# A change to a kernel

A Trainium2 kernel in raw Bass. Each change is traced through the code before it is run; then its result is given, and at the end why.

## The inputs

From the reference program:

~~~python
kernel_name = 'mk_conv_attn_hybrid_d2_conv_nchw128_r2_bd0cf8'
~~~

The reference program's inputs, by name, type and shape:

~~~text
x: float32 [16, 64, 56, 56]
L0_conv_w2: float32 [64, 64, 1, 3]
L0_conv_p6w: float32 [1, 64, 7, 1]
L0_conv_w7: float32 [64, 1, 1, 5]
L0_conv_w8: float32 [64, 1, 5, 5]
L0_conv_p9w: float32 [1, 1, 7, 64]
L1_attn_mask: bool [4, 2048]
L1_attn_wq_w: float32 [1024, 64]
L1_attn_wq_b: float32 [1024]
L1_attn_wk_w: float32 [1024, 64]
L1_attn_wk_b: float32 [1024]
L1_attn_wv_w: float32 [1024, 64]
L1_attn_wv_b: float32 [1024]
L1_attn_dense_w: float32 [64, 1024]
L1_attn_dense_b: float32 [64]
L1_ffn_gate_w: float32 [32, 64]
L1_ffn_gate_b: float32 [32]
L1_ffn_weight1: float32 [32, 65, 256]
L1_ffn_weight2: float32 [32, 257, 64]
~~~

## The kernel

This version passes the check below. Parts that the changes do not touch are left out, as marked.

~~~python
import math
import concourse.bass as bass
from concourse import mybir
from contextlib import ExitStack
F32, F16, BF16 = mybir.dt.float32, mybir.dt.float16, mybir.dt.bfloat16
ALU = mybir.AluOpType
ACT = mybir.ActivationFunctionType
AX = mybir.AxisListType
P = 128
IMAGES, C, H, W = 16, 64, 56, 56
S = H * W
PAIRS = IMAGES // 2
HEADS = 16
FEAT = HEADS * C
NCHUNK = FEAT // P
ROWS = 8
PIX = ROWS * W
NPIX = S // PIX
TILES = (S + P - 1) // P
LAST = S - (TILES - 1) * P
GROUP = 2 * PIX // P
GROUPS = [(g, min(GROUP, TILES - g)) for g in range(0, TILES, GROUP)]
NG = len(GROUPS)
SUB = PIX // 2
COLGROUP = 8
STEPS = 2 * NPIX
EXPERTS, HIDDEN = 32, 256
PADH, PITCH = H + 8, W + 6
GSIZE = 4 + PADH * PITCH + 8
PADH2, PADW2 = H + 6, W + 4
SPLIT = PITCH // 2
COLS = SPLIT + 6
HALFP = 2 * H
COLGROUPS = [(g, min(COLGROUP, COLS - g)) for g in range(0, COLS, COLGROUP)]
STRIP = 32
TURN = STRIP // 2
# ... lines 37 to 43 stand in the diff
YT_TILES = [None, None, 0, 1]
SUM_TILES = [None, None, 1, 5]
STD_TILES = [None, None, 6, 10]
SCALE_TILES = [None, None, 8, 12]
SPLIT_TILES = [None, 0, 9, 13]
UTS_TILES = [None, 2, 12, 18]
DIAGONALS = 8
HALVES = (slice(0, C), slice(C, P))
CORR_SCALE = -1.0 / math.sqrt(S * 7 * C)
FIRST_TAPS = TAPS[:25 - DIAGONALS] + TAPS[25:]
# ... lines 54 to 60 stand in the diff
FRONT_SLOTS = {SLOTS + 1 + n: n for n in range(NPIX)}
LN2_SLOTS = {27: 0, 43: 1, 59: 2, 67: 3}
ALL_SLOTS = 68
BACK = 4
LN_EPS, GN_EPS, DEN_EPS = 1e-5, 1e-5, 1e-5
CONV_PARTS = [((2 * g * ROWS, (2 * g + 1) * ROWS), ROWS) for g in range(NG - 1)]
CONV_PARTS += [((H - ROWS, H - ROWS // 2), ROWS // 2)]
def slot_of_step(j, lag):
    return j >= lag and (j - lag) % 4 == 0 and (j - lag) // 4 < STEPS
def tile_rows(t):
    return LAST if t == TILES - 1 else P
class Signal:
    def __init__(self, sem, per_pair, setup=0, unit=1):
        self.sem, self.per, self.setup, self.unit = sem, per_pair, setup, unit
    def first(self, n):
        return self.sem, n * self.unit
    def at(self, pair, n):
        return self.sem, pair * (self.per * self.unit) + (self.setup + n) * self.unit
    def after(self, n):
        return self.sem, (self.setup + PAIRS * self.per + n) * self.unit
def program(nc, x, w2, p6w, w7, w8, p9w, wq_w, wq_b, wk_w, wk_b, wv_w, wv_b, dense_w, dense_b,
            gate_w, gate_b, weight1, weight2, ident_c, avg_c, cst_c, cs_c,
            out, t_keep, w_keep, o_keep):
    ctx = ExitStack()
    with ctx:
        ctx.enter_context(nc.allow_non_contiguous_dma(reason="small weights"))
        def sb(name, shape, dtype=F32):
            return ctx.enter_context(nc.sbuf_tensor(name, shape, dtype))
        def signal(name, per_pair=0, setup=0, unit=1):
            return Signal(ctx.enter_context(nc.semaphore(name)), per_pair, setup, unit)
        arena = sb("arena", [P, S + GSIZE + PADH2 * PADW2])
        X = arena[:, 0:S]
        G = arena[:, S:S + GSIZE]
        def g_window(row, col, rows):
            at = 4 + row * PITCH + col
            return G[:, at:at + rows * PITCH].rearrange("p (h w) -> p h w", w=PITCH)[:, :, 0:W]
        T2 = arena[:, S + GSIZE:].rearrange("p (h w) -> p h w", w=PADW2)
        QSIZE = NCHUNK * PIX
        region = sb("region", [P, COLS * P + 2 * S])
        Q = [region[:, i * QSIZE:(i + 1) * QSIZE].rearrange("p (c n) -> p c n", n=PIX) for i in range(3)]
        UCOL = region[:, 0:COLS * P].rearrange("p (j c) -> p j c", c=P)
        un1 = region[:, 0:TILES * P]
        E = region[:, QSIZE:QSIZE + 2 * FEAT].rearrange("p (b f) -> p b f", b=2)
        AT = [region[:, QSIZE + (2 + i) * FEAT:QSIZE + (3 + i) * FEAT] for i in range(2)]
        KT = region[:, QSIZE + 4 * FEAT:QSIZE + 7 * FEAT].rearrange("p (b f) -> p b f", b=3)
        LG = region[0:C, COLS * P:COLS * P + S]
        WT = region[:, COLS * P:COLS * P + TILES * C].rearrange("p (t e) -> p t e", e=C)
        EW = region[0:C, COLS * P + S:COLS * P + 2 * S]
        Y = sb("Y", [P, S])
        un2 = sb("un2", [P, TILES * P])
        UN = {1: un1.rearrange("p (g c) -> p g c", c=C),
# ... lines 112 to 124 left out
        PRODUCT = [uhl.bitcast(F32)[:, i * 2 * PIX:(i + 1) * 2 * PIX] for i in range(3)]
        EQ = sb("EQ", [P, 2, 2, PIX])
# ... lines 127 to 143 left out
        DS = sb("DS", [P, PIX])
        OS = sb("OS", [P, 2, PIX])
# ... lines 146 to 175 left out
        def pair_uses(last):
            uses = []
            for k in range(KTILES):
# ... lines 179 to 202 left out
        final_uses += [(("add", q, n), "ABC"[(q * NPIX + n) % 3]) for q in range(PAIRS) for n in range(NPIX)]
        spans = {
            "setup": [(k, misc()) for k in ("wk", "wq", "wd", "vd", "w2", "gw")]
            + [("gmean", misc()), ("gvar", misc())] + front_uses() + correlation_uses() + back_uses(False),
            "loop": pair_uses(False), "last": pair_uses(True), "final": final_uses}
        order, base = {}, {}
        count = dict.fromkeys("ABCDE", 0)
        for span, uses in spans.items():
            base[span] = dict(count)
            for key, a in uses:
                count[a] += 1
                order[span, key] = (a, count[a] - base[span][a])
            if span == "loop":
                per_pair = {a: count[a] - base[span][a] for a in "ABCDE"}
                count = {a: base[span][a] + (PAIRS - 1) * per_pair[a] for a in "ABCDE"}
# ... lines 218 to 220 left out
        class Here:
            def __init__(self, span, pair=0):
                self.span, self.pair = span, pair
            def value(self, a, n):
                if self.span == "loop":
                    return self.pair * per_pair[a] + (base["loop"][a] + n)
                return base[self.span][a] + n
            def area(self, key):
                return ps[order[self.span, key][0]]
            def room(self, key):
                a, n = order[self.span, key]
                return emptied_s[a].sem, self.value(a, n - 1 + spare[a])
            def filled(self, key):
                a, n = order[self.span, key]
                return filled_s[a].sem, self.value(a, n)
            def emptied(self, key):
                a, n = order[self.span, key]
                return emptied_s[a].sem, self.value(a, n + spare[a])
            def all_emptied(self, keys):
                return list({order[self.span, k][0]: self.emptied(k) for k in keys}.values())
            def all_before(self, which="ABC"):
                return [(emptied_s[a].sem, self.value(a, spare[a])) for a in which]
            def fill(self, key):
                return filled_s[order[self.span, key][0]].sem, 1
            def empty(self, key):
                return emptied_s[order[self.span, key][0]].sem, 1
# ... lines 247 to 250 left out
        def passed(eng):
            eng.sem_inc(waits_passed.sem, 1)
# ... lines 253 to 262 left out
        product_ready = signal("product_ready", POOL_PIECES, setup=-POOL_PIECES)
        pool_taps = signal("pool_taps", POOL_PIECES, setup=-POOL_PIECES)
# ... lines 265 to 319 left out
        lower, upper = slice(0, C), slice(C, P)
        ew = slice(COLS * P + S, COLS * P + 2 * S)
# ... lines 322 to 329 left out
        def _(sp):
# ... lines 331 to 335 left out
            for i in range(2):
                half = slice(i * C, (i + 1) * C)
# ... lines 338 to 347 left out
            sp.dma_start(X, x_v[0:P, :]).then_inc(x_loaded.sem, 16)
# ... lines 349 to 353 left out
            def pair_of_images(here):
                pair = here.pair
                for w in here.all_before():
                    sp.wait_ge(*w)
                    passed(sp)
                if here.span == "loop":
                    sp.dma_start(X, x_v[bass.ds((pair + 1) * P, P), :]).then_inc(x_loaded.sem, 16)
# ... lines 361 to 363 left out
                passed(sp)
                if here.span == "loop":
# ... lines 366 to 368 left out
            with sp.Fori(0, PAIRS - 1) as pair:
                pair_of_images(Here("loop", pair))
# ... lines 371 to 393 left out
            last_load(4)
            for w in end.all_emptied([("eo", 0), ("eo", 1)]):
                sp.wait_ge(*w)
            sp.dma_start(o_keep, EO).then_inc(o_stored.sem, 16)
            sp.wait_ge(*o_stored.after(1))
            sp.wait_ge(*od_zeroed.after(1))
            o_v = o_keep.rearrange("(q i) e o -> i e q o", i=2)
            for first, half in ((0, C), (2, 0), (4, C), (6, 0)):
                for i in range(2):
                    at, qs = half + i * EXPERTS, slice(first, first + 2)
                    sp.dma_start(OD[at:at + EXPERTS, qs, i * C:(i + 1) * C],
                                 o_v[i][:, qs]).then_inc(od_loaded.sem, 16)
            for k in range(PAIRS):
                b, n = last_buffer(k)
                q = LAST_ORDER[k]
                for w in end.all_emptied([("add", k, n) for n in range(NPIX)]):
                    sp.wait_ge(*w)
                sp.dma_start(out_v[q * P:(q + 1) * P, :], LT[b]).then_inc(last_out[b].sem, 16)
                if 2 <= k < PAIRS - BACK + 1:
                    last, turns = last_buffer(k - 1)
                    sp.wait_ge(*last_out[last].after(turns))
                    last_load(k - 1 + BACK)
            for b in range(1 + BACK):
                sp.wait_ge(*last_out[b].after(sum(last_buffer(k)[0] == b for k in range(PAIRS))))
        @block.gpsimd
        def _(pool):
            pool.memset(W2B, 0.0)
            pool.memset(GWB, 0.0)
            pool.memset(SEL[:, :, :, :, :], 0.0)
            pool.memset(NEG1[:, :], -1.0)
            pool.memset(NEGH[:, :], -0.5)
            pool.memset(BD[:, :, :], 0.0)
            pool.memset(ST[:, :, :, :], 1.0).then_inc(zeroed.sem, 1)
            pool.memset(arena[:, S:], 0.0)
            pool.memset(small[:, 2 * FEAT:], 0.0)
            for u in (region, un2):
                pool.memset(u[:, (TILES - 1) * P:TILES * P], 0.0)
            pool.memset(PT[:, :, :], 1.0).then_inc(zeroed.sem, 1)
            pool.wait_ge(*loaded.first(1))
            def deviations(sums, std, pair, g, turn):
                pool.wait_ge(*sums.at(pair, g + 1))
                passed(pool)
                pool.tensor_scalar(ST[:, g % 2, 2, :], ST[:, g % 2, 1, :], 1.0 / C, LN_EPS, ALU.mult, ALU.add)\
                    .then_inc(variance.sem, 1)
                pool.wait_ge(*turn)
                pool.tensor_tensor(out=ST[:, g % 2, 3, :], in0=ST[:, g % 2, 2, :], op=ALU.pow,
                                   in1=NEGH[:, 0:1].broadcast_to([P, 2 * GROUP])).then_inc(std.sem, 1)
            def group_norm(here):
                pool.wait_ge(*here.emptied("gvar"))
                pool.tensor_tensor(out=MV[:, 7:8], in0=MV[:, 6:7], in1=NEGH[:, 0:1], op=ALU.pow)\
# ... lines 444 to 449 stand in the diff
                        pool.wait_ge(*un1_ready.at(pair, t // GROUP + 1))
                    if k >= 3:
                        pool.wait_ge(*products_done(k - 3, here))
                    r = tile_rows(t)
                    pool.tensor_tensor(
                        out=UA[0:r, k % 3], op=ALU.mult,
                        in0=UN[1][0:r, 2 * t + i:2 * t + i + 1, :].broadcast_to([r, 2, C]),
                        in1=CS[0:r, t, :].unsqueeze(2).broadcast_to([r, 2, C]),
                    ).then_inc(ua_ready.sem, 1)
                    if k in STD_TILES:
# ... lines 460 to 473 stand in the diff
                        pool.wait_ge(*here.filled(("rb", s - 2, 3)))
                    passed(pool)
                    parts = RS3[:, s % 2]
                    pool.tensor_copy(parts, RR[:, 1]).then_inc(gstep.sem, 1)
                    pool.wait_ge(*gstep.at(pair, 3 * s + 1))
                    pool.tensor_tensor(out=RR[:, 2], in0=RR[:, 1], in1=parts,
                                       op=ALU.subtract).then_inc(gstep.sem, 1)
                    pool.wait_ge(*gstep.at(pair, 3 * s + 2))
                    passed(pool)
                    pool.tensor_copy(parts[32:64], RR[32:64, 2])
                    pool.tensor_copy(parts[64:96], RR[64:96, 2]).then_inc(gstep.sem, 1)
                    pool.wait_ge(*gstep.at(pair, 3 * s + 3))
                    pool.tensor_tensor(out=parts[64:96], in0=RR[64:96, 2], in1=parts[64:96],
                                       op=ALU.subtract).then_inc(split_ready.sem, 1)
                    pool.wait_ge(*split_ready.at(pair, s + 1))
                    passed(pool)
# ... lines 490 to 497 stand in the diff
                for g in range(2) if here.span == "loop" else ():
                    deviations(ln1_sums, ln1_std, pair + 1, g, variance.at(pair, 3 + NG + g))
            group_norm(Here("setup"))
            for g in range(2):
                deviations(ln1_sums, ln1_std, 0, g, variance.first(g + 1))
            with pool.Fori(0, PAIRS - 1) as pair:
                pair_of_images(Here("loop", pair))
            pair_of_images(Here("last", PAIRS - 1))
            pool.wait_ge(*Here("last").emptied("pool_turned"))
            pool.memset(OD, 0.0).then_inc(od_zeroed.sem, 1)
        @block.scalar
        def _(act):
            act.wait_ge(*zeroed.first(1))
            act.wait_ge(*loaded.first(1))
            def front(here, chunks):
                for n in chunks:
                    key = ("t2", n)
                    act.wait_ge(*here.filled(key))
                    act.activation(T2[:, 3 + n * ROWS:3 + (n + 1) * ROWS, 2:2 + W],
                                   here.area(key)[:, 0:PIX].rearrange("p (h w) -> p h w", w=W),
                                   ACT.Copy).then_inc(*here.empty(key))
            def tokens(here, which, g):
                key, (t, m) = ({1: "yt", 2: "yt2"}[which], g), GROUPS[g]
                act.wait_ge(*here.filled(key))
                src = here.area(key)[:, 0:m * P].rearrange("p (t c) -> p t c", c=P)
                full = m if g < NG - 1 else m - 1
                ins = act.activation(UT[which][:, t:t + full, :], src[:, 0:full], ACT.Copy)
                if full < m:
                    ins = act.activation(UT[which][0:LAST, t + full, :], src[0:LAST, full], ACT.Copy)
                ins.then_inc(*here.empty(key))
            def high_part(pair, g):
                t, m = GROUPS[g]
                act.wait_ge(*un1_ready.at(pair, g + 1))
                act.activation(UHL[:, 2 * t:2 * t + 2 * m, 0, :], UN[1][:, 2 * t:2 * t + 2 * m, :], ACT.Copy)\
                    .then_inc(u_high.sem, 1)
            def split_tokens(here, g):
                for i in range(2):
                    key, (t, m) = ("uts", i, g), GROUPS[g]
                    n = min(S - t * P, m * P)
                    act.wait_ge(*here.filled(key))
                    act.activation(UTS[i][:, t * P:t * P + n], here.area(key)[:, 0:512].bitcast(F16)[:, 0:n],
                                   ACT.Copy).then_inc(*here.empty(key))
            def routing_weights(here):
                for g in range(2):
                    key, m = ("wt", g), (16 if g == 0 else TILES - 16)
                    act.wait_ge(*here.filled(key))
                    src = here.area(key)[:, 0:m * C].rearrange("p (t e) -> p t e", e=C)
                    full = m if g == 0 else m - 1
                    ins = act.activation(WT[:, 16 * g:16 * g + full, :], src[:, 0:full], ACT.Copy)
                    if full < m:
                        ins = act.activation(WT[0:LAST, 16 * g + full, :], src[0:LAST, full], ACT.Copy)
                    ins.then_inc(*here.empty(key))
            def columns(here):
                for g, (j, m) in enumerate(COLGROUPS):
                    key = ("ucol", g)
                    act.wait_ge(*here.filled(key))
                    act.activation(UCOL[0:HALFP, j:j + m, :],
                                   here.area(key)[0:HALFP, 0:m * P].rearrange("p (j c) -> p j c", c=P),
                                   ACT.Copy).then_inc(*here.empty(key))
            def back(here, pair, routing):
                if routing:
                    shares(here)
                for g in range(2):
                    tokens(here, 1, g)
                if routing:
                    routing_weights(here)
                for g in range(2):
                    high_part(pair, g)
                    if g == 0:
                        split_tokens(here, 0)
            def shares(here):
                act.wait_ge(*lmax_ready.at(here.pair, 1))
                act.activation(EW, LG, ACT.Exp, bias=MX[:, 8:9], accum_out=MX[:, 9:10])\
                    .then_inc(exp_ready.sem, 1)
                act.wait_ge(*l2_ready.at(here.pair, 1))
                act.activation(L2, L2, ACT.Exp, bias=MX[:, 8:9]).then_inc(exp_ready.sem, 1)
            def tap_product(here, pair, m):
                g, k = m % POOL_UNITS, m // POOL_UNITS
                if m == 0:
                    act.wait_ge(*g_ready.at(pair, 1))
                if m >= 3:
                    act.wait_ge(*pool_taps.at(pair, m - 2))
                act.activation(PRODUCT[m % 3].rearrange("p (h w) -> p h w", w=W),
                               g_window(2 * g * ROWS + 2 * (k // 5), 2 * (k % 5) - 4, 2 * ROWS),
                               ACT.Copy, scale=W8C[:, k:k + 1]).then_inc(product_ready.sem, 1)
            def products_out(here, i):
                for b in range(1 + i):
                    key = ("kv", i, b)
                    wide = FEAT // (1 + i)
                    act.wait_ge(*here.filled(key))
                    act.activation(AT[i][:, b * wide:(b + 1) * wide], here.area(key)[:, 0:wide], ACT.Copy)\
                        .then_inc(*here.empty(key))
            def pair_of_images(here):
                pair = here.pair
                for k in range(KTILES):
                    r = tile_rows(k % TILES)
                    act.wait_ge(*here.filled(("kp", k)))
                    act.activation(E[0:r, k % 2], here.area(("kp", k))[0:r, :], ACT.Exp,
                                   bias=NEG1[0:r, 0:1]).then_inc(e_ready.sem, 1)
                    if k in YT_TILES:
                        tokens(here, 1, YT_TILES.index(k))
                    if k in SPLIT_TILES[2:]:
# ... lines 600 to 605 stand in the diff
                for j in range(ALL_SLOTS):
                    if j < SLOTS:
                        key = ("qp", *divmod(j, 4))
                        act.wait_ge(*here.filled(key))
# ... lines 610 to 617 stand in the diff
                        front(here, [FRONT_SLOTS[j]])
                if here.span == "loop":
                    columns(here)
                for g, (t, m) in enumerate(GROUPS):
                    key, n = ("u2", g), min(S - t * P, m * P)
                    act.wait_ge(*here.filled(key))
                    act.activation(U2[:, t * P:t * P + n], here.area(key)[:, 0:n], ACT.Copy)\
                        .then_inc(*here.empty(key))
                for n in range(NPIX):
                    key = ("lg", n)
                    act.wait_ge(*here.filled(key))
                    act.activation(LG[:, n * PIX:(n + 1) * PIX], here.area(key)[0:C, 0:PIX], ACT.Identity,
                                   bias=GBC[:, 0:1]).then_inc(*here.empty(key))
                if here.span == "loop":
                    back(here, pair + 1, True)
                else:
                    shares(here)
                    routing_weights(here)
            start = Here("setup")
            act.wait_ge(*zeroed.first(2))
            front(start, range(NPIX))
            columns(start)
            back(start, 0, False)
            with act.Fori(0, PAIRS - 1) as pair:
                pair_of_images(Here("loop", pair))
            pair_of_images(Here("last", PAIRS - 1))
            end = Here("final")
            act.wait_ge(*end.filled("hid"))
            act.activation(HID, end.area("hid")[:, :].rearrange("p (a e b) -> p a e b", a=2, b=IMAGES),
                           ACT.Gelu).then_inc(*end.empty("hid"))
        @block.vector
        def _(dve):
            links = [0]
            now = [vstep.first]
            def link(ins):
                links[0] += 1
                ins.then_inc(vstep.sem, 1)
                dve.wait_ge(*now[0](links[0]))
            for a in "DE":
                dve.sem_inc(emptied_s[a].sem, 1)
            dve.wait_ge(*zeroed.first(1))
            dve.wait_ge(*loaded.first(1))
            for n, one in (("k", 1.0), ("q", 1.0), ("v", 0.0)):
                w = WNAT[n]
                link(dve.tensor_copy(ST[:, 0, 0, 0:NCHUNK], w[:, :, 0, C - 1]))
                link(dve.tensor_tensor(out=w[:, :, 0, :], in0=w[:, :, 0, :], op=ALU.subtract,
                                       in1=ST[:, 0, 0, 0:NCHUNK].unsqueeze(2).broadcast_to([P, NCHUNK, C])))
                link(dve.tensor_scalar(w[:, :, 0, C - 1], WB[n], one, None, ALU.add))
                dve.tensor_copy(w[:, :, 1, :], w[:, :, 0, :]).then_inc(prepared.sem, 1)
            for k in range(3):
                for i in range(2):
                    half = slice(i * C, (i + 1) * C)
# ... lines 670 to 679 left out
            for m in range(3):
                rows = slice(32 * m, 32 * m + 32)
                for j in range(2):
# ... lines 683 to 685 left out
                    link(dve.tensor_tensor(out=SEL[:, j, m, j, :].rearrange("p (g c h) -> p g c h", g=2, h=2),
                                           in0=rows_of_heads[:, 0, 0:2], in1=rows_of_heads[:, 1, 0:2],
                                           op=ALU.add))
            turns = IDN[:, :].rearrange("p (j a r) -> p j a r", a=2, r=TURN)
            link(dve.tensor_tensor(out=FOLD[:, :].rearrange("p (j r) -> p j r", r=TURN),
                                   in0=turns[:, :, 0], in1=turns[:, :, 1], op=ALU.add))
            link(dve.tensor_tensor(out=BOTH[:, :], in0=IDN[:, 0:C], in1=IDN[:, C:P], op=ALU.add))
# ... lines 693 to 717 left out
            def group_norm(pair, n):
                if n == 0:
                    dve.wait_ge(*x_loaded.at(pair, 1))
                dve.bn_stats(out=BS[:, n, :], in_=X[:, n * PIX:(n + 1) * PIX]).then_inc(stats.sem, 1)
                if n == NPIX - 1:
                    dve.wait_ge(*stats.at(pair, NPIX))
                    passed(dve)
                    dve.bn_aggr(out=MV[:, 0:2], in_=BS[:, :, :]).then_inc(gn_mean.sem, 1)
            def group_norm_variance(here):
# ... lines 727 to 730 left out
                dve.tensor_tensor(out=MV[:, 5:6], in0=MV[:, 4:5], in1=MV[:, 1:2], op=ALU.add)\
                    .then_inc(*here.empty("gmean"))
            def group_norm_spread(here):
                dve.wait_ge(*here.filled("gvar"))
                dve.tensor_scalar(MV[:, 6:7], here.area("gvar")[:, 0:1], GN_EPS, None, ALU.add)\
                    .then_inc(*here.empty("gvar"))
            def group_norm_apply(pair):
                dve.wait_ge(*gn_scale.at(pair, 1))
                dve.tensor_scalar(g_window(4, 0, H), X.rearrange("p (h w) -> p h w", w=W),
                                  MV[:, 2:3], MV[:, 7:8], ALU.subtract, ALU.mult).then_inc(g_ready.sem, 1)
            piece = [0]
            def depthwise(here, pair, count, limit=PIECES):
                first = here.span == "setup"
                end = min(piece[0] + count, FIRST_PIECES if first else limit)
                for m in range(piece[0], end):
                    if first:
                        (which, k), g = FIRST_TAPS[m // NG], m % NG
                        if m >= NG:
                            dve.wait_ge(*taps_done.first(m - NG + 1))
                    elif m < DVE_PIECES:
                        which, k, g = 8, m // (NG - POOL_UNITS), POOL_UNITS + m % (NG - POOL_UNITS)
                        if m >= NG - POOL_UNITS:
                            dve.wait_ge(*taps_done.at(pair, m - (NG - POOL_UNITS) + 1))
                    else:
                        (which, k), g = TAPS[25 + (m - DVE_PIECES) // NG], (m - DVE_PIECES) % NG
                        if m == DVE_PIECES:
                            dve.wait_ge(*pool_taps.at(pair, POOL_PIECES))
                        if m >= DVE_PIECES + NG or g >= POOL_UNITS:
                            dve.wait_ge(*taps_done.at(pair, m - NG + 1))
                    if m == 0:
                        dve.wait_ge(*g_ready.at(pair, 1))
                    row = 2 * g * ROWS
                    rows = min(2 * ROWS, H - row)
                    if which == 8:
                        window, w = g_window(row + 2 * (k // 5), 2 * (k % 5) - 4, rows), W8C
                    else:
                        window, w = T2[:, row + 3:row + rows + 3, k:k + W], W7C
                        if k == 0:
                            for at in here.all_emptied([("t2", n) for n in range(2 * g, min(2 * g + 2, NPIX))]):
                                dve.wait_ge(*at)
                    chunk = X[:, row * W:(row + rows) * W].rearrange("p (h w) -> p h w", w=W)
                    dve.scalar_tensor_tensor(out=chunk, in0=window, scalar=w[:, k:k + 1], in1=chunk,
                                             op0=ALU.mult, op1=ALU.add).then_inc(taps_done.sem, 1)
                piece[0] = end
            def taps(here):
# ... lines 776 to 783 left out
                dve.tensor_tensor(out=L10[:, 3, :], in0=L10[:, 3, :], in1=D7[:, :], op=ALU.add)\
# ... lines 785 to 792 left out
            def conv_residual(here, pair, g):
                key, (parts, rows) = ("conv", g), CONV_PARTS[g]
                dve.wait_ge(*here.filled(key))
                if g == 0:
                    dve.wait_ge(*(taps_done.first(FIRST_PIECES) if here.span == "setup"
                                  else taps_done.at(pair, PIECES)))
                for b, row in enumerate(parts):
                    cut = slice(row * W, (row + rows) * W)
                    for i in range(2):
                        ins = dve.tensor_tensor(
                            out=Y[HALVES[i], cut], in0=here.area(key)[HALVES[i ^ b], i * 512:i * 512 + rows * W],
                            in1=X[HALVES[i], cut], op=ALU.add)
                ins.then_inc(*here.empty(key))
            def norm_part(here, which, sums, g, part):
# ... lines 807 to 809 left out
                if part == 0:
                    dve.wait_ge(*here.emptied(({1: "yt", 2: "yt2"}[which], g)))
                    link(dve.tensor_reduce(out=st[:, 0], in_=u, axis=AX.X, op=ALU.add))
# ... lines 813 to 818 left out
                else:
                    dve.tensor_reduce(out=st[:, 1], in_=SQ[:, 0:2 * m, :], axis=AX.X, op=ALU.add)\
# ... lines 821 to 841 left out
            def routing(here):
                for w in here.all_emptied([("lg", n) for n in range(NPIX)]):
                    dve.wait_ge(*w)
                passed(dve)
                if here.span == "loop":
                    dve.wait_ge(*pool_taps.at(here.pair + 1, POOL_PIECES))
                    passed(dve)
# ... lines 849 to 867 left out
            def back(here, pair, before):
                if before is None:
                    depthwise(here, pair, 51)
                    taps(here)
                    depthwise(here, pair, FIRST_PIECES)
                else:
                    depthwise(here, pair, PIECES)
# ... lines 875 to 902 left out
            def head_matrices(here, i):
                for g in range(2):
# ... lines 905 to 908 left out
                    for hh in range(2):
                        for cs in range(2):
                            half = slice(hh * C, (hh + 1) * C)
# ... lines 912 to 914 left out
            def q_features(here, s, cc):
# ... lines 916 to 920 left out
                dve.scalar_tensor_tensor(
                    out=Q[s % 3][:, 2 * cc:2 * cc + 2, :], in0=EQ[:, cc % 2], scalar=1.0,
                    in1=here.area(key)[:, :].rearrange("p (c n) -> p c n", c=2)[:, :, 0:PIX],
                    op0=ALU.min, op1=ALU.max).then_inc(*here.empty(key))
            def q_scale(here, s, cc):
                key = ("rb", s, cc)
                q = Q[s % 3][:, 2 * cc:2 * cc + 2, :]
                dve.wait_ge(*here.filled(key))
                dve.tensor_tensor(out=q, in0=q, op=ALU.mult,
                                  in1=here.area(key)[:, :].rearrange("p (c n) -> p c n", c=2)[:, :, 0:PIX])\
                    .then_inc(*here.empty(key))
            def den_parts(here, s):
                n = s // 2
                dve.wait_ge(*here.filled(("den", s)))
                dve.tensor_tensor(out=DS[:, :], in0=here.area(("den", s))[:, 0:PIX],
                                  in1=CST[:, n * PIX:(n + 1) * PIX], op=ALU.mult)\
                    .then_inc(*here.empty(("den", s)))
            def den_guard(here, s):
                dve.wait_ge(*here.filled(("dsum", s)))
                dve.tensor_scalar(RR[:, 0], here.area(("dsum", s))[0:96, 0:SUB], DEN_EPS, None, ALU.add)\
                    .then_inc(*here.empty(("dsum", s)))
            def den_reciprocal(here, s):
                dve.wait_ge(*here.emptied(("dsum", s)))
                if s >= 1:
                    dve.wait_ge(*split_ready.at(here.pair, s))
                dve.reciprocal(RR[:, 1], RR[:, 0]).then_inc(recip_ready.sem, 1)
            def out_parts(here, s):
                n = s // 2
                dve.wait_ge(*here.filled(("out", s)))
                dve.tensor_tensor(out=OS[:, s % 2], in0=here.area(("out", s))[:, 0:PIX],
                                  in1=CST[:, n * PIX:(n + 1) * PIX], op=ALU.mult)\
                    .then_inc(*here.empty(("out", s)))
            def out_residual(here, n):
                cut = slice(n * PIX, (n + 1) * PIX)
                dve.wait_ge(*here.filled(("fold", n)))
                dve.scalar_tensor_tensor(out=Y[:, cut], in0=here.area(("fold", n))[:, 0:PIX],
                                         scalar=DBC[:, 0:1], in1=Y[:, cut], op0=ALU.add, op1=ALU.add)\
                    .then_inc(*here.empty(("fold", n)))
            def pair_of_images(here):
                pair = here.pair
                conv = here.span == "loop"
                for k in range(KTILES):
                    k_features(here, k)
                    for g in (2, 3):
                        if 0 <= k - SUM_TILES[g] < 4:
                            norm_part(here, 1, ln1_sums, g, k - SUM_TILES[g])
                    if k in SCALE_TILES:
                        norm1_scale(pair, SCALE_TILES.index(k))
                    if k in SPLIT_TILES:
                        low_part(pair, SPLIT_TILES.index(k))
                    if conv and STATS_TILE <= k < STATS_TILE + NPIX:
                        group_norm(pair + 1, k - STATS_TILE)
                    if conv and k == CENTRE_TILE:
                        group_norm_variance(here)
                    if conv and k == SPREAD_TILE:
                        group_norm_spread(here)
                    if conv and k == NORM_TILE:
                        group_norm_apply(pair + 1)
                    if conv and k > NORM_TILE:
                        depthwise(here, pair + 1, K_PIECES)
                for i in range(2):
                    head_matrices(here, i)
                for j in range(ALL_SLOTS):
                    if 1 <= j <= SLOTS:
                        q_features(here, *divmod(j - 1, 4))
                    if slot_of_step(j, PARTS_LAG):
                        out_parts(here, (j - PARTS_LAG) // 4)
                    if 0 <= j - RB_LAG < SLOTS:
                        q_scale(here, *divmod(j - RB_LAG, 4))
                    if j in FOLD_SLOTS:
                        out_residual(here, FOLD_SLOTS[j])
                    if slot_of_step(j, DEN_LAG):
                        den_parts(here, (j - DEN_LAG) // 4)
                    if slot_of_step(j, SUM_LAG):
                        den_guard(here, (j - SUM_LAG) // 4)
                    if slot_of_step(j, RECIP_LAG):
                        den_reciprocal(here, (j - RECIP_LAG) // 4)
                    for part in range(4):
                        if j - 1 - part in LN2_SLOTS:
                            norm_part(here, 2, ln2_sums, LN2_SLOTS[j - 1 - part], part)
                    if j - 7 in LN2_SLOTS:
                        norm_scale(2, ln2_std, pair, LN2_SLOTS[j - 7]).then_inc(un2_ready.sem, 1)
                    if conv:
                        depthwise(here, pair + 1, Q_PIECES[j % 4], DVE_PIECES) if j < SLOTS + POOL_LAG else \
                            depthwise(here, pair + 1, DRAIN_PIECES)
                norm_sums(here, 2, ln2_sums, NG - 1)
                norm_scale(2, ln2_std, pair, NG - 1).then_inc(un2_ready.sem, 1)
                if conv:
                    depthwise(here, pair + 1, FRONT_PIECES)
                if here.span == "loop":
                    back(here, pair + 1, pair)
                else:
                    routing(here)
                    shares(here)
                    pool_sums(here)
                    pooled(here)
            for n in range(NPIX):
                group_norm(0, n)
            group_norm_variance(start)
            group_norm_spread(start)
            group_norm_apply(0)
            back(start, 0, None)
            assert links[0] == VSETUP, links[0]
            with dve.Fori(0, PAIRS - 1) as pair:
                links[0] = piece[0] = 0
                now[0] = lambda n: vstep.at(pair, n)
                pair_of_images(Here("loop", pair))
                assert links[0] == VLOOP, links[0]
            links[0] = 0
            now[0] = lambda n: vstep.at(PAIRS - 1, n)
            pair_of_images(Here("last", PAIRS - 1))
            end = Here("final")
            dve.memset(ONES, 1.0).then_inc(ones_ready.sem, 1)
# ... lines 1034 to 1038 left out
            for k in range(PAIRS):
# ... lines 1040 to 1042 left out
                for n in range(NPIX):
                    key, cut = ("add", k, n), slice(n * PIX, (n + 1) * PIX)
                    dve.wait_ge(*end.filled(key))
                    dve.tensor_tensor(out=LT[b][:, cut], in0=end.area(key)[:, 0:PIX], in1=LT[b][:, cut],
                                      op=ALU.add).then_inc(*end.empty(key))
        @block.tensor
        def _(pe):
# ... lines 1050 to 1064 left out
            for h in range(HEADS):
                c, half = h // 2, slice(h % 2 * C, (h % 2 + 1) * C)
# ... lines 1067 to 1085 left out
            def front(here, pair, chunks):
                for n in chunks:
# ... lines 1088 to 1091 left out
                    for k in range(3):
                        ins = pe.matmul(here.area(key)[:, 0:PIX], W2T[:, k, :],
# ... lines 1094 to 1112 left out
            def turned_correlations(here):
                pe.wait_ge(*here.emptied("t3"))
                pe.wait_ge(*here.room("t3t"))
                passed(pe)
# ... lines 1117 to 1121 left out
            def conv(here, g):
                key, (parts, rows) = ("conv", g), CONV_PARTS[g]
                pe.wait_ge(*here.room(key))
                passed(pe)
                first = here.span == "setup"
# ... lines 1127 to 1136 left out
                if g == 0:
                    pe.wait_ge(*here.emptied("t3t"))
                    passed(pe)
                    for w in here.all_emptied([("t2", m) for m in range(NPIX)]):
                        pe.wait_ge(*w)
                    passed(pe)
# ... lines 1143 to 1146 left out
            def to_tokens(here, which, g):
                key, (t, m) = ({1: "yt", 2: "yt2"}[which], g), GROUPS[g]
                pe.wait_ge(*here.room(key))
                passed(pe)
# ... lines 1151 to 1154 left out
            def split_tokens(here, pair, g):
                pe.wait_ge(*u_split.at(pair, g + 1))
                for i in range(2):
                    key, (t, m) = ("uts", i, g), GROUPS[g]
                    pe.wait_ge(*here.room(key))
                    passed(pe)
# ... lines 1161 to 1166 left out
            def routing_weights(here):
                pe.wait_ge(*w_ready.at(here.pair, 1))
                for g in range(2):
                    key = ("wt", g)
                    pe.wait_ge(*here.room(key))
                    passed(pe)
# ... lines 1173 to 1177 left out
            def pool_tokens(here):
# ... lines 1179 to 1181 left out
                passed(pe)
# ... lines 1183 to 1187 left out
            def pool_turned(here):
                pe.wait_ge(*here.emptied("pool"))
                pe.wait_ge(*here.room("pool_turned"))
                passed(pe)
                for i in range(2):
                    half, experts = HALVES[i], slice(i * EXPERTS, (i + 1) * EXPERTS)
# ... lines 1194 to 1196 left out
            def back(here, pair, routing):
# ... lines 1198 to 1200 left out
                for g in (0, 1):
                    pe.wait_ge(*here.emptied(("conv", g)))
                    passed(pe)
# ... lines 1204 to 1213 left out
            def k_project(here, k):
# ... lines 1215 to 1220 left out
                for n in range(2):
                    cut = slice(n * 512, (n + 1) * 512)
                    for m, w in enumerate((WKH, WKL)):
                        ins = pe.matmul(here.area(key)[0:r, cut], UTS[i][:, t * P:t * P + r], w[:, cut],
# ... lines 1225 to 1244 left out
            def head_matrices(here, i):
                for b in range(1 + i):
                    pe.wait_ge(*here.emptied(("kv", i, b)))
                for g in range(2):
                    key = ("m", i, g)
                    pe.wait_ge(*here.room(key))
                    for h in range(8 * g, 8 * g + 8):
                        c = h // 2 % 4
                        half = slice(h % 2 * C, (h % 2 + 1) * C)
# ... lines 1254 to 1256 left out
            def q_project(here, s, cc):
# ... lines 1258 to 1260 left out
                for a in range(2):
                    c = 2 * cc + a
                    for m, w in enumerate((WQH, WQL)):
                        ins = pe.matmul(here.area(key)[:, a * 512:a * 512 + PIX], w[:, c * P:(c + 1) * P],
                                        UTS[i][:, n * PIX:(n + 1) * PIX], start=m == 0, stop=m == 1)
                ins.then_inc(*here.fill(key))
            def q_denominators(here, s, g):
                key, i = ("den", s), s % 2
                if g == 0:
                    pe.wait_ge(*here.room(key))
                    if s < 2:
                        for w in here.all_emptied([("m", i, 0), ("m", i, 1)]):
                            pe.wait_ge(*w)
                        passed(pe)
                for w in here.all_emptied([("qp", s, 2 * g), ("qp", s, 2 * g + 1)]):
                    pe.wait_ge(*w)
                for j in range(STRIPS):
                    c = STRIPS * g + j
                    ins = pe.matmul(here.area(key)[j * STRIP:(j + 1) * STRIP, 0:PIX], KK[i][:, c, :],
# ... lines 1280 to 1303 left out
            def q_output(here, s, cc):
# ... lines 1305 to 1308 left out
                for c in (2 * cc, 2 * cc + 1):
                    ins = pe.matmul(here.area(key)[:, 0:PIX], MW[i][:, c, :], Q[s % 3][:, c, :],
# ... lines 1311 to 1315 left out
            def q_fold(here, n):
# ... lines 1317 to 1319 left out
                for i in range(2):
                    ins = pe.matmul(here.area(key)[i * C:(i + 1) * C, 0:PIX], FOLD[:, :], OS[:, i],
                                    start=True, stop=True)
                ins.then_inc(*here.fill(key))
            def pair_of_images(here):
# ... lines 1325 to 1327 left out
                for k in range(KTILES + 2):
                    if k < KTILES:
# ... lines 1330 to 1336 left out
                    if here.span == "loop" and k == MEAN_TILE:
                        group_norm(here, pair + 1, "gmean")
                    if here.span == "loop" and k == VAR_TILE:
# ... lines 1340 to 1342 left out
                for j in range(ALL_SLOTS):
# ... lines 1344 to 1356 left out
                    if here.span == "loop" and j in FRONT_SLOTS:
# ... lines 1358 to 1362 left out
                if here.span == "loop":
                    correlations(here)
                for g, (t, m) in enumerate(GROUPS):
# ... lines 1366 to 1368 left out
                    passed(pe)
# ... lines 1370 to 1376 left out
                for n in range(NPIX):
                    key = ("lg", n)
                    pe.wait_ge(*here.room(key))
                    pe.matmul(here.area(key)[0:C, 0:PIX], GWT[:, :], U2[:, n * PIX:(n + 1) * PIX],
                              start=True, stop=True).then_inc(*here.fill(key))
                if here.span == "loop":
# ... lines 1383 to 1392 left out
            with pe.Fori(0, PAIRS - 1) as pair:
                pair_of_images(Here("loop", pair))
# ... lines 1395 to 1418 left out
            for k in range(PAIRS):
# ... lines 1420 to 1423 left out
                for n in range(NPIX):
                    key = ("add", k, n)
                    pe.wait_ge(*end.room(key))
                    pe.matmul(end.area(key)[:, 0:PIX], OD[:, LAST_ORDER[k], :],
                              LFULL[b][:, n * PIX:(n + 1) * PIX], start=True, stop=True)\
# ... lines 1429 to 1467 left out
~~~

## The check

Each version is built for the chip and then run in the instruction-level simulator with its race detector on. The run must end, and the outputs must be finite and agree with the reference within bounds. A version can fail by a data race, a semaphore race, a deadlock, NaN or inf, wrong values, a read of memory that it has not written, or a refusal by the build. The simulator fills memory that was never written with NaN and refuses most reads of bytes that still belong to an earlier tile.

## Change 1, to the kernel above

~~~diff
--- before.py
+++ after.py
@@ -37,7 +37,7 @@
 STRIPS = P // STRIP
 KTILES = 2 * TILES
 TAPS = [(8, k) for k in range(25)] + [(7, k) for k in (0, 1, 3, 4)]
-POOL_UNITS = 2
+POOL_UNITS = 3
 POOL_PIECES = 25 * POOL_UNITS
 DVE_PIECES = 25 * (NG - POOL_UNITS)
 PIECES = DVE_PIECES + (len(TAPS) - 25) * NG
@@ -54,7 +54,8 @@
 FIRST_PIECES = len(FIRST_TAPS) * NG
 STATS_TILE, MEAN_TILE, CENTRE_TILE, VAR_TILE, SPREAD_TILE, NORM_TILE = 3, 13, 13, 15, 16, 18
 K_PIECES, FRONT_PIECES, Q_PIECES, DRAIN_PIECES = 1, PIECES, (1, 0, 0, 1), 1
-PRODUCT_SLOT, POOL_LAG = 3, 4
+PRODUCT_TILE, PRODUCT_SLOT, POOL_LAG = 20, 3, 4
+TILE_PRODUCTS = KTILES - PRODUCT_TILE
 SLOTS = 4 * STEPS
 DEN_LAG, SUM_LAG, RECIP_LAG, RB_LAG, OUT_LAG, PARTS_LAG, FOLD_LAG = 4, 5, 6, 8, 9, 13, 18
 FOLD_SLOTS = {8 * n + FOLD_LAG: n for n in range(NPIX)}
@@ -444,6 +445,14 @@
                     .then_inc(gn_scale.sem, 1)
             def pair_of_images(here):
                 pair = here.pair
+                def tap_sum(m):
+                    cut = slice(m % POOL_UNITS * 2 * PIX, (m % POOL_UNITS + 1) * 2 * PIX)
+                    if m >= POOL_UNITS:
+                        pool.wait_ge(*pool_taps.at(pair + 1, m - POOL_UNITS + 1))
+                        passed(pool)
+                    pool.wait_ge(*product_ready.at(pair + 1, m + 1))
+                    pool.tensor_tensor(out=X[:, cut], in0=X[:, cut], in1=PRODUCT[m % 3],
+                                       op=ALU.add).then_inc(pool_taps.sem, 1)
                 for k in range(KTILES):
                     i, t = divmod(k, TILES)
                     if i == 0 and t % GROUP == 0:
@@ -460,14 +469,8 @@
                         deviations(ln1_sums, ln1_std, pair, STD_TILES.index(k), variance.at(pair, STD_TILES.index(k) - 1))
                     if here.span == "loop" and k == SPREAD_TILE:
                         group_norm(here)
-                def tap_sum(m):
-                    cut = slice(m % POOL_UNITS * 2 * PIX, (m % POOL_UNITS + 1) * 2 * PIX)
-                    if m >= POOL_UNITS:
-                        pool.wait_ge(*pool_taps.at(pair + 1, m - POOL_UNITS + 1))
-                        passed(pool)
-                    pool.wait_ge(*product_ready.at(pair + 1, m + 1))
-                    pool.tensor_tensor(out=X[:, cut], in0=X[:, cut], in1=PRODUCT[m % 3],
-                                       op=ALU.add).then_inc(pool_taps.sem, 1)
+                    if here.span == "loop" and k >= PRODUCT_TILE:
+                        tap_sum(k - PRODUCT_TILE)
                 def split(s):
                     pool.wait_ge(*recip_ready.at(pair, s + 1))
                     if s >= 2:
@@ -490,8 +493,8 @@
                 for j in range(ALL_SLOTS):
                     if slot_of_step(j, RECIP_LAG + 1):
                         split((j - RECIP_LAG - 1) // 4)
-                    if here.span == "loop" and POOL_LAG <= j < POOL_LAG + POOL_PIECES:
-                        tap_sum(j - POOL_LAG)
+                    if here.span == "loop" and POOL_LAG <= j < POOL_LAG + POOL_PIECES - TILE_PRODUCTS:
+                        tap_sum(TILE_PRODUCTS + j - POOL_LAG)
                     if j - 5 in LN2_SLOTS:
                         deviations(ln2_sums, ln2_std, pair, LN2_SLOTS[j - 5], variance.at(pair, 3 + LN2_SLOTS[j - 5]))
                 deviations(ln2_sums, ln2_std, pair, NG - 1, variance.at(pair, 2 + NG))
@@ -600,6 +603,8 @@
                         high_part(pair, SPLIT_TILES.index(k))
                     if k in UTS_TILES:
                         split_tokens(here, UTS_TILES.index(k))
+                    if here.span == "loop" and k >= PRODUCT_TILE:
+                        tap_product(here, pair + 1, k - PRODUCT_TILE)
                     if k == TILES + 2:
                         products_out(here, 0)
                 products_out(here, 1)
@@ -610,8 +615,8 @@
                         act.activation(EQ[:, j % 2], here.area(key)[:, :]
                                        .rearrange("p (c n) -> p c n", c=2)[:, :, 0:PIX],
                                        ACT.Exp, bias=NEG1[:, 0:1]).then_inc(eq_ready.sem, 1)
-                    if here.span == "loop" and PRODUCT_SLOT <= j < PRODUCT_SLOT + POOL_PIECES:
-                        tap_product(here, pair + 1, j - PRODUCT_SLOT)
+                    if here.span == "loop" and PRODUCT_SLOT <= j < PRODUCT_SLOT + POOL_PIECES - TILE_PRODUCTS:
+                        tap_product(here, pair + 1, TILE_PRODUCTS + j - PRODUCT_SLOT)
                     if j in LN2_SLOTS:
                         tokens(here, 2, LN2_SLOTS[j])
                     if here.span == "loop" and j in FRONT_SLOTS:
~~~

### Trace

1. The hunks in order.
 - Constants: `POOL_UNITS` 2→3. This alters `POOL_PIECES`, `DVE_PIECES`, `PIECES` and the per-pair counts of `product_ready` and `pool_taps`.
 - Constants: `PRODUCT_TILE` = 20 and `TILE_PRODUCTS` are new.
 - gpsimd: `tap_sum` moves above the tile loop. It touches X, PRODUCT, `product_ready` and `pool_taps`.
 - gpsimd tile loop: `tap_sum(k - PRODUCT_TILE)` for k >= 20, loop span only. The old definition goes.
 - gpsimd slot loop: the remaining sums, shifted by `TILE_PRODUCTS`.
 - scalar tile loop: `tap_product` for k >= 20. It reads G and W8C and writes PRODUCT, which aliases `uhl`.
 - scalar slot loop: the remaining products, shifted alike.

2. Numbers. S = 3136, PIX = 448, NPIX = 7, TILES = 25 and KTILES = 50. GROUP = 7, so NG = 4.
 - Before: `POOL_PIECES` = 50, `DVE_PIECES` = 25·2 = 50, `PIECES` = 50 + 4·4 = 66.
 - After: `POOL_PIECES` = 75, `DVE_PIECES` = 25·1 = 25, `PIECES` = 25 + 16 = 41.
 - `TILE_PRODUCTS` = 30.
 - Tiles 20..49 carry m = 0..29. Scalar slots 3..47 carry m = 30..74, and gpsimd slots 4..48 carry the same. All 75 occur once, and `ALL_SLOTS` = 68 covers them.

3. Does the third unit stay in bounds and off the vector engine's part of X? For m % 3 = 2, `cut` is 1792:2688, below 3136. The vector engine's g = 3 starts at row 48, with `rows = min(16, 8)`, so it covers X columns 2688:3136. The ranges are disjoint. The window for g = 2 starts at row 32 + 2·(k//5) and has 16 rows, so its last row is 55, inside PADH = 64.

4. Does PRODUCT overwrite UHL while the matmuls still read it? PRODUCT is 3·896·4 = 10752 bytes of `uhl`. The last high part is written at k = 13 (`SPLIT_TILES`). The last `split_tokens` on scalar is at k = 18, where `act.wait_ge(*here.filled(key))` waits for the tensor engine's ("uts", i, 3). ScalarE's queue is strict FIFO, as the Trainium skill's PSUM page states, and that wait sits before the first product at k = 20. For the printed readers this holds. The lines that define `uhl` are left out.

5. Are the first products ready in time? `tap_product` m = 0 has `act.wait_ge(*g_ready.at(pair, 1))`. It is fed by `group_norm_apply` on vector at k = 18, which waits on `gn_scale` from gpsimd at k = 16. Scalar at k = 20 has already issued Exp for tiles 0..20, so vector can reach 18. For m = 3 at k = 23, scalar waits `pool_taps.at(pair, 1)`, which gpsimd's k = 20 supplies. No cycle arises at these trips.

6. Semaphore base: `pool_taps` has setup = -POOL_PIECES, so `at(pair + 1, n)` is (pair + 1)·75 − 75 + n, that is n for pair 0. For m >= 3 `tap_sum` waits for m − 2, its own unit's previous sum, which is consistent with three units. With three product buffers, m − 2 is also the count that frees buffer m % 3.

7. Now the vector engine, whose code is not in the diff but whose constants moved. In the tile loop: `if conv and k > NORM_TILE: depthwise(here, pair + 1, K_PIECES)`. `K_PIECES` = 1 and no limit is passed, so `limit=PIECES`. The loop sets `piece[0] = 0`. Tile 19 issues m = 0, tile 43 issues m = 24, tile 44 issues m = 25, and tile 49 would issue m = 30.
 - Before, 31 pieces stayed under `DVE_PIECES` = 50.
 - Now m = 25 equals `DVE_PIECES`. It takes the else branch: `if m == DVE_PIECES: dve.wait_ge(*pool_taps.at(pair, POOL_PIECES))`.
 - That is a wait for all 75 sums, placed at tile 44.

8. Can gpsimd reach 75 while vector stands at tile 44? The tile loop supplies at most 30. The others come in the slot loop: j = 4, 5 and 6 would give m = 30, 31 and 32. At j = 7, `slot_of_step(7, RECIP_LAG + 1)` is true and `split(0)` comes before `tap_sum`. Its first line is `pool.wait_ge(*recip_ready.at(pair, s + 1))`. `recip_ready` is incremented only by vector's `den_reciprocal`, at slot j = 6 of the vector slot loop, which follows tile 49. So gpsimd stops at no more than 33 sums, with 75 needed.

9. Might the count be met by another increment? `pool_taps` is incremented only in `tap_sum`. Pair 0 starts from zero and 33 < 75, so no stale value satisfies it. The Q-phase calls do pass `DVE_PIECES` as limit, but the tile-loop call does not, so nothing holds m at 24.

10. Does the stop come even earlier on gpsimd? At k = 48 it waits `products_done(k - 3, here)` for product 45, which probably needs vector's `k_features` of tile 45. Those bodies are left out, and the argument of step 8 does not need them.

11. Setup is unaffected: there `end` uses `FIRST_PIECES` and the `first` branch, which has no `pool_taps` wait. The stall belongs to the first loop trip.

12. Weighing. X ranges, PRODUCT reuse and counts close on the printed lines. The cycle is certain on every schedule: vector at tile 44 waits for 75 sums, while gpsimd cannot pass slot 7 without a reciprocal that vector issues later. No race or wrong value shows before it. The forecast is a deadlock in pair 0.

Verdict before the run: it deadlocks (chance of passing: 3 in 100).

### Result

The version deadlocked.

~~~text
DeadlockException: Deadlock detected!
simulate(): machine quiescent with 15 timeline(s) still parked — deadlock:
  Core 0: ACT waits for PE, PE waits for ACT.
  The program has branches, so an instruction said to be still to come may never run.
  Core 0: ACT is stuck at I-2033 (Activation, kernel.py:598): ps_B_filled (Sem101) is 32 and must be >= 33. PE I-6381 (Matmult, kernel.py:1229) adds 1 on each pass of its loop, and PE is stuck in that loop at I-7068; 144 more instructions would add to it.
  Core 0: PE is stuck at I-7068 (Matmult, kernel.py:1229): ps_B_emptied (Sem106) is 31 and must be >= 32. ACT I-2477 (Activation, kernel.py:519) would add 1, but comes 222 instructions after I-2033, where ACT is stuck; 144 more instructions would add to it.
  Core 0: DVE is stuck at I-11149 (FusedRegOps, just
~~~

## Trying a fix

Steps 7 and 8 found this fault. The message shows its wake: PE needs `ps_B_emptied` 32 and has 31, ACT needs `ps_B_filled` 33 and has 32; DVE's line is cut. The repair must keep the tile loop's `depthwise` below `DVE_PIECES` = 25.

~~~diff
--- before.py
+++ after.py
@@ -983,5 +983,5 @@
                         group_norm_apply(pair + 1)
                     if conv and k > NORM_TILE:
-                        depthwise(here, pair + 1, K_PIECES)
+                        depthwise(here, pair + 1, K_PIECES, DVE_PIECES)
                 for i in range(2):
                     head_matrices(here, i)
~~~

Tiles 19 to 43 issue pieces 0 to 24 and the later tiles none. Piece 25, with its wait for 75 sums, moves to slot 60; gpsimd needs only reciprocals from slot 46 or earlier to finish at its slot 48. The limit leaves all 41 pieces issued. What remains open is an unprinted alias of `uhl` or an unprinted count that breaks with products at tiles 20 to 49; the printed readers are ordered before them, so a pass is likely. Chance of passing: 86 in 100.

The patched version passed the check.

The run confirms that the limit removes the stall and that no second fault hid behind it in the simulator; a chip was not tried. The patch cures the fault. It gives up pieces in tiles 44 to 49. The forecast's "gpsimd needs only reciprocals" is false: from `split(2)` on each split also waits for the tensor engine's ("rb", s - 2, 3), its slot 32 also waits for `ln2_sums`, and each sum waits for `product_ready`. Its `uhl` worry was a guess at left-out lines.

## Why change 1 failed

The rule comes from the code: a wait must not stand, on its engine, ahead of an instruction that its producer needs. In the passing kernel the same unlimited call reached only 31 pieces, under `DVE_PIECES` = 50, so the distance between the two numbers, and no limit, kept the wait for the sums out of the tile loop. A chip would hang too (not run); the Trainium skill's page on debugging hangs names unsatisfiable semaphore waits as a cause.

The trace in hindsight. Steps 7 and 8 decided the case and hold. The patched run bears out step 9's remark that nothing held m at 24: one limit there was enough. Step 10 rested on left-out bodies and said so; the part of the message that is shown does not name gpsimd's place. Step 4's view of `uhl` also rested on a left-out definition; the patched version keeps those lines and met no race there in the simulator. The message's ACT and PE pair was not foreseen, but fits a vector engine parked in the tile loop.

To carry over. When a constant that splits work between engines changes, recount every call that advances the shared piece counter, including unchanged ones, and check that none now reaches the piece that waits for the other engine before the waiting engine has issued what that other engine needs from it to meet the wait.
